# A change to a kernel

A Trainium2 kernel in raw Bass. Each change is traced through the code before it is run; then its result is given, and at the end why.

## The inputs

From the reference program:

~~~python
kernel_name = 'mk_decoder_postln_d2_seqx_r4_80c7e3'
~~~

The reference program's inputs, by name, type and shape:

~~~text
x: float32 [8, 256, 256]
ctx_1024: float32 [8, 120, 256]
L0_attn_kernel: float32 [3, 16, 256, 64]
L0_attn_WO: float32 [1, 1024, 256]
L0_xattn_Wq: float32 [256, 256]
L0_xattn_bq: float32 [256]
L0_xattn_Wk: float32 [256, 256]
L0_xattn_bk: float32 [256]
L0_xattn_Wv: float32 [256, 256]
L0_xattn_bv: float32 [256]
L0_xattn_Wo: float32 [256, 256]
L0_xattn_bo: float32 [256]
L0_ffn_w_gate: float32 [1024, 256]
L0_ffn_w_up: float32 [1024, 256]
L0_ffn_w_down: float32 [256, 1024]
L1_attn_ln1_g: float32 [256]
L1_attn_ln1_b: float32 [256]
L1_attn_ln2_g: float32 [256]
L1_attn_ln2_b: float32 [256]
L1_attn_Wq: float32 [256, 256]
L1_attn_bq: float32 [256]
L1_attn_Wk: float32 [256, 256]
L1_attn_bk: float32 [256]
L1_attn_Wv: float32 [256, 256]
L1_attn_bv: float32 [256]
L1_attn_Wi: float32 [256, 1]
L1_attn_bi: float32 [1]
L1_attn_Wf: float32 [256, 1]
L1_attn_bf: float32 [1]
L1_attn_Wo: float32 [256, 256]
L1_attn_bo: float32 [256]
L1_attn_W1: float32 [256, 768]
L1_attn_b1: float32 [768]
L1_attn_W2: float32 [768, 256]
L1_attn_b2: float32 [256]
L1_xattn_Wq: float32 [256, 256]
L1_xattn_bq: float32 [256]
L1_xattn_Wk1: float32 [256, 256]
L1_xattn_bk1: float32 [256]
L1_xattn_Wk2: float32 [256, 256]
L1_xattn_bk2: float32 [256]
L1_xattn_Wv1: float32 [256, 256]
L1_xattn_bv1: float32 [256]
L1_xattn_Wv2: float32 [256, 256]
L1_xattn_bv2: float32 [256]
L1_xattn_Wo: float32 [256, 256]
L1_xattn_bo: float32 [256]
L1_xattn_g0: float32 [256]
L1_xattn_beta0: float32 [256]
L1_xattn_g1: float32 [256]
L1_xattn_beta1: float32 [256]
L1_ffn_cn_w1: float32 [256, 256]
L1_ffn_cn_b1: float32 [256]
L1_ffn_cn_w2: float32 [256, 128]
L1_ffn_cn_b2: float32 [128]
L1_ffn_cn_w3: float32 [128, 64]
L1_ffn_cn_b3: float32 [64]
L1_ffn_cn_w4: float32 [64, 1]
L1_ffn_cn_b4: float32 [1]
L1_ffn_gc_w1: float32 [256, 128]
L1_ffn_gc_b1: float32 [128]
L1_ffn_gc_w2: float32 [128, 64]
L1_ffn_gc_b2: float32 [64]
L1_ffn_gc_w3: float32 [64, 1]
L1_ffn_gc_b3: float32 [1]
L1_ffn_adaptive_range: float32 [1]
~~~

## The kernel

This version passes the check below. Parts that the changes do not touch are left out, as marked.

~~~python
from contextlib import ExitStack
import concourse.bass as bass
from concourse import mybir
ALU = mybir.AluOpType
ACT = mybir.ActivationFunctionType
AX = mybir.AxisListType
F32 = mybir.dt.float32
BF16 = mybir.dt.bfloat16
P = 128
EPS = 1e-5
MAGIC = 12582912.0
COL_NAMES = ["L0_xattn_bq", "L0_xattn_bk", "L1_attn_ln1_g", "L1_attn_ln1_b", "L1_attn_ln2_g",
# ... lines 13 to 16 left out
             "L1_xattn_g1", "L1_xattn_beta1"]
SCALAR_NAMES = ["L1_attn_bf", "L1_attn_bi", "L1_ffn_cn_b4", "L1_ffn_gc_b3", "L1_ffn_adaptive_range"]
class Signal:
    def __init__(self, sem, per, before=0, stride=1):
        self.sem, self.per, self.before, self.stride = sem, per, before, stride
    def at(self, it, k):
        return it * self.per + self.before + self.stride * (k - 1) + 1
def first_pass(it):
    return isinstance(it, int) and it == 0
def decoder(nc, I, out):
    x = I["x"]
    B, S, D = x.shape
    H, DH0 = I["attn_q"].shape[1:]
    DH = D // H
    KD = D // P
    NB = 2
    M = I["ctx_turned"].shape[3] // NB
    NI = B // NB
    T = NB * S // P
    TS = S // P
    N = NB * S
    J = H * DH0 // P
    HC = P // DH
    F0 = I["ffn_gate"].shape[1]
    F1 = I["L1_attn_W1"].shape[1]
    C0, C1 = F0 // P, F1 // P
# ... lines 43 to 49 stand in the diff
        def sb(name, shape, dt=F32):
            return es.enter_context(nc.sbuf_tensor(name, shape, dt))
        def signal(name, per=1):
            return Signal(es.enter_context(nc.semaphore(name)), per)
        def signals(name, steps, each=1):
            sem = es.enter_context(nc.semaphore(name))
            return {n: Signal(sem, each * len(steps), each * i) for i, n in enumerate(steps)}
        def signal_rounds(name, steps, rounds=1):
            sem = es.enter_context(nc.semaphore(name))
            return [Signal(sem, rounds * len(steps), i, len(steps)) for i in range(len(steps))]
        PS = es.enter_context(nc.psum_tensor("PS", [P, 8, 512], F32))
        def bank(n):
            return PS[:, n, :]
        def bank16(n):
            return PS[:, n, :].bitcast(BF16)
        SCORE_X = (2, 0)
        TOKEN_X = (3, 6)
        WEIGH_X = (6, 6, 6, 1)
        ATTEND = (4, 5, 3, 6)
        SCORE_1 = (3, 4, 5, 6)
        MLP_OUT = (2, 1)
        QUERY_1 = (2, 0)
        BACK, OUT_1 = (0, 3), (1, 4)
        HIDDEN, CROSSED = (2, 6), (1, 0)
        TURN_BANK = {"x1": (0, 1), "h": (0, 1), "m": (0, 1), "x4": (0, 1), "z0": (0, 0), "c0": (1, 0)}
        VALUE_FILL = (7, 6, 7, 7, 7, 7, 7, 7)
# ... lines 76 to 151 left out
        V, Q, K, E, R = 0, 4096, 8192, 12288, 16384
# ... lines 153 to 226 left out
        state = (view(work, E, P, [KD, N]), view(x2_room, 0, P, [KD, N]))
# ... lines 228 to 232 left out
        twist = view(x1_room, 0, P, [NB, KD, S])
# ... lines 234 to 274 left out
        k0_done, k0_kept = signal("k0_done", J), signal("k0_kept", J)
# ... lines 276 to 298 left out
            "h_steps", ("max", "clip", "inverse", "later scale", "scale", "rounding"), T)
        h_q = signal("h_q", T)
        hq_turned, hq_kept = signal("hq_turned", T), signal("hq_kept", T)
        y3_done = signal("y3_done", TS)
        vm_done, vm_kept = signal("vm_done", TS), signal("vm_kept", TS)
        om_done, om_biased, om_kept = signal("om_done", TS), signal("om_biased", TS), signal("om_kept", TS)
        fi_done = signal("fi_done", NB)
        fi_exp, fi_ln = signal_rounds("fi_act_steps", ("exp", "ln"))
        fi_z, fi_abs, fi_min, fi_log, lf_ready, bias_ready = signal_rounds(
            "fi_dve_steps", ("z", "abs z", "min(z, 0)", "log sigmoid", "log f in columns", "bias"))
        frow_done, fcol_done = signal("frow_done", NB), signal("fcol_done")
        expo_done, decay_done = signal("expo_done", NB), signal("decay_done", NB)
        am_done = signal("am_done", T)
        den_done, dinv_done, gated_done = signal("den_done", T), signal("dinv_done", T), signal("gated_done", T)
        xm_done = signal("xm_done", T)
        z1_done, z1_kept, lm_done, mt_done = (signal(n, C1) for n in ("z1_done", "z1_kept", "lm_done", "mt_done"))
        xr_part, xr_done = signal("xr_part"), signal("xr_done")
        y4_done = signal("y4_done", TS)
        GX = NB * KD
        q1_done, q1_kept = signal("q1_done", NB), signal("q1_kept", NB)
        s1_done, m1_done, p1_done = (signal(n, GX * HC) for n in ("s1_done", "m1_done", "p1_done"))
        i1_done, v1p_done, av1_done = (signal(n, 2 * GX) for n in ("i1_done", "v1p_done", "av1_done"))
        o1_kept = signal("o1_kept", GX)
        o1_turned = signal("o1_turned", TS)
        z0g_done = signal("z0g_done", NB)
        y5_done, y5_biased = signal("y5_done", TS), signal("y5_biased", TS)
# ... lines 325 to 337 stand in the diff
        final_turned = signal("final_turned", NB)
        gg1_done, gg2_done, gg3_done = signal_rounds("gg_pe_steps", ("layer 1", "layer 2", "layer 3"), NB)
        gg1_kept, gg2_kept, gg3_tanh = signal_rounds("gg_act_steps", ("gelu 1", "gelu 2", "tanh"), NB)
        base_done = signal("base_done", NB)
        N_CONST = 12
        N_ZEROED = 1
        N_SMALL = 8
        N_COLS = 3
        blk = es.enter_context(nc.Block())
        def by_tile(w, k):
            return w.rearrange("(k p) n -> p k n", k=k)
        def load_x(sp, it):
            if not first_pass(it):
                sp.wait_ge(normed["1"].sem, normed["1"].at(it - 1, NB))
            sp.dma_start(xa[:, :, :], x[it * NB:(it + 1) * NB].rearrange("b (t p) d -> p (b t) d", p=P)).then_inc(x_in.sem, 16)
        def load_x_turned(sp, it):
            if not first_pass(it):
                sp.wait_ge(k0_done.sem, k0_done.at(it - 1, J))
            sp.dma_start(turned_x[:, :, :], I["x_turned"][it]).then_inc(xt_in.sem, 16)
        def load_ctx_turned(sp, it):
            if not first_pass(it):
                sp.wait_ge(k1_done.sem, k1_done.at(it - 1, 2))
            sp.dma_start(ctxt[:, :, :], I["ctx_turned"][it]).then_inc(ctx_in_s.sem, 16)
        def store(sp, it):
            sp.wait_ge(normed["out"].sem, normed["out"].at(it, NB))
            sp.dma_start(out[it * NB:(it + 1) * NB].rearrange("b (t p) d -> p (b t) d", p=P), y[:, :, :]).then_inc(out_sent.sem, 16)
# ... lines 364 to 410 left out
        def _(pe):
# ... lines 412 to 439 left out
            def values0(it, n):
# ... lines 441 to 443 left out
                elif n > 1:
# ... lines 445 to 460 left out
            def keys0(it, j, halves=(0, 1)):
                if 0 in halves:
                    if j == 0:
                        pe.wait_ge(q0_kept.sem, q0_kept.at(it, J))
                    elif j == 3:
                        pe.wait_ge(p1_done.sem, p1_done.at(it - 1, GX * HC))
                    elif j == 7:
                        pe.wait_ge(gg3_tanh.sem, gg3_tanh.at(it - 1, NB))
                    else:
                        pe.wait_ge(k0_kept.sem, k0_kept.at(it, 3 if j == 4 else j))
                for k in halves:
                    mm = pe.matmul(bank(KEY_FILL[j]), wk0[:, k, j * P:(j + 1) * P], turned_x[:, k, :],
                                   start=(k == 0), stop=(k == KD - 1))
                if 1 in halves:
                    mm.then_inc(k0_done.sem, 1)
# ... lines 476 to 492 left out
                    if j < 2:
                        pe.wait_ge(v0_kept.sem, 2 * T - 1 + j)
                    else:
                        pe.wait_ge(q0_kept.sem, j - 1)
                    for k in range(KD):
                        mm = pe.matmul(bank(7 - j % 2), wq0[:, k, j * P:(j + 1) * P], turned_x[:, k, :],
                                       start=(k == 0), stop=(k == KD - 1))
                    mm.then_inc(q0_done.sem, 1)
                pe.wait_ge(got["k0"].sem, 16)
                first_keys0(0)
            def first_keys0(j):
                if j < 2:
                    pe.wait_ge(q0_kept.sem, J - 1 + j)
                else:
                    pe.wait_ge(k0_kept.sem, j - 1)
                for k in range(KD):
                    mm = pe.matmul(bank(7 - j % 2), wk0[:, k, j * P:(j + 1) * P], turned_x[:, k, :],
                                   start=(k == 0), stop=(k == KD - 1))
                mm.then_inc(k0_done.sem, 1)
            def warm():
                pe.wait_ge(ones_ready.sem, 1)
                for n in range(10):
                    pe.matmul(bank(0)[:, 0:P], ones[:, :], ones[:, :], start=True, stop=True)
            def scores0(it, u, last=None):
                j, b = u // NB, u % NB
                if u == 0:
# ... lines 519 to 525 stand in the diff
                    pe.wait_ge(k0_kept.sem, k0_kept.at(it, j + 1))
                for st in range(TS):
                    for hh in range(2):
                        rows = slice(hh * DH0, (hh + 1) * DH0)
                        mm = pe.matmul(bank(2 * (u % 2) + hh)[:, st * S:(st + 1) * S],
                                       q0[rows, j, b * S + st * P:b * S + (st + 1) * P],
                                       k0[rows, j, b, :], start=True, stop=True)
                        if st == TS - 1:
                            mm.then_inc(s0_done.sem, 1)
            def turn0(it, u, last=None):
                pe.wait_ge(n0_done.sem, n0_done.at(it, u + 1))
                if u > 0:
                    pe.wait_ge(t0_kept_v.sem, t0_kept_v.at(it, u))
                    pe.wait_ge(t0_kept_a.sem, t0_kept_a.at(it, u))
                elif last is not None:
                    pe.wait_ge(k0_kept.sem, k0_kept.at(it, J))
                for n in range(2 * TS * TS):
                    hh, tt, st = n // 4, n // 2 % 2, n % 2
                    for half in range(2):
                        rows = slice(64 * half, 64 * (half + 1))
                        mm = pe.transpose(bank(4 + half)[:, n * 64:(n + 1) * 64],
                                          e0[u % 3][rows, st, hh, tt * P:(tt + 1) * P], ident[rows, rows])
                        if n == 2 * TS * TS - 1:
                            mm.then_inc(t0_done.sem, 1)
            def weigh0(it, u, last):
                j, b = u // NB, u % NB
                if u == 0 and last is not None:
                    pe.wait_ge(summed["out"].sem, summed["out"].at(last, NB))
                elif u == 0:
# ... lines 555 to 618 left out
            def scores_x(it, n):
# ... lines 620 to 622 left out
                elif n % 4 == 0:
# ... lines 624 to 641 left out
            def weigh_x(it, m, then=None):
# ... lines 643 to 648 left out
                elif m < NB * KD - 1:
# ... lines 650 to 786 left out
                for kv in range(2):
                    for r in range(HP):
                        mm = pe.matmul(bank(2)[32 * r:32 * r + 32, g % 2 * S:(g % 2 + 1) * S], v1p[:, par, r, kv, :, :], e1[:, par, r, kv, :],
                                       start=(par == 0 and kv == 0), stop=(par == 1 and kv == 1))
                mm.then_inc(av1_done.sem, 1)
            def turn_back(it, b):
                pe.wait_ge(o1_kept.sem, o1_kept.at(it, KD * (b + 1)))
                for ts in range(TS):
                    for c in range(KD):
                        mm = pe.transpose(bank(BACK[b])[:, ts * D + c * P:ts * D + (c + 1) * P],
                                          o1[:, c, b * S + ts * P:b * S + (ts + 1) * P], ident[:, :])
                mm.then_inc(o1_turned.sem, 1)
            def out_1(it, b, halves=(0, 1)):
                pe.wait_ge(kept["z0"].sem, kept["z0"].at(it, b + 1))
                for ts in halves:
                    mm = project_rows(it, turned_a, c_w["Wo"], KD, D, TS * b + ts, OUT_1[b])
                if 1 in halves:
                    mm.then_inc(y5_done.sem, 1)
            def net_1(it, b):
                pe.wait_ge(kept["c0"].sem, kept["c0"].at(it, b + 1))
                project_columns(n_w1, b, HIDDEN[b], turned_a).then_inc(hh1_done.sem, 1)
            def net_1_crossed(it, b, halves=(0, 1)):
                for c in halves:
                    for k, lhs in enumerate((n_w1[:, 0, c * P:(c + 1) * P], n_w1_negated[:, c * P:(c + 1) * P])):
                        mm = pe.matmul(bank(CROSSED[b])[:, c * S:(c + 1) * S], lhs, turned_a[:, KD - 1 - k, b * S:(b + 1) * S],
                                       start=(k == 0), stop=(k == KD - 1))
# ... lines 813 to 834 stand in the diff
                mm.then_inc(gg1_done.sem, 1)
            def global_net_2(it, b):
                pe.wait_ge(gg1_kept.sem, gg1_kept.at(it, b + 1))
                pe.matmul(bank(5)[0:G3, 2 + b:3 + b], g_w2[:, :], gh1[:, b:b + 1], start=True, stop=True).then_inc(gg2_done.sem, 1)
            def global_net_3(it, b):
# ... lines 840 to 877 stand in the diff
                turn_final(it, 0, then)
                net_3(it, 2, 1)
                net_4(it, 2, 1)
            def turn_final(it, b, then=None):
                n = (7, 6)[b]
                pe.wait_ge(st_done[b].sem, st_done[b].at(it, CYCLES))
                if b == 0 and then is not None:
                    pe.wait_ge(k0_kept.sem, k0_kept.at(then, J - 1))
                for ts in range(TS):
                    for c in range(KD):
                        mm = pe.transpose(bank(n)[:, ts * D + c * P:ts * D + (c + 1) * P],
                                          turned_a[:, c, b * S + ts * P:b * S + (ts + 1) * P], ident[:, :])
                mm.then_inc(final_turned.sem, 1)
            def attn0(it, last=None, then=None):
                if last is None:
                    scores0(it, 1)
                    for j in range(1, 6):
                        first_keys0(j)
                    scores0(it, 2)
                    scores0(it, 3)
                    turn0(it, 0)
                    first_keys0(6)
                    first_keys0(7)
                    scores0(it, 4)
                    turn0(it, 1)
                    context0_keys(it)
                    scores0(it, 5)
                else:
                    keys0(it, J - 1, (0,))
                    scores0(it, 1, last)
                    keys0(it, J - 1, (1,))
# ... lines 909 to 1043 left out
            def cross1(it, then=None):
# ... lines 1045 to 1049 left out
                    queries0(then, 6, (1,))
                for n in range(0, GX * HC, 2):
                    scores_1(it, n)
                    if n == 0:
                        turn_normed(it, "x4", xs["4"], 1)
                    if then is not None and n == 2:
                        queries0(then, 7)
                    if n == 4:
                        queries_1(it, 1, (0,))
                    if n == 8:
                        queries_1(it, 1, (1,))
                    if n == 20:
                        turn_back(it, 0)
                    if then is not None and n in (12, 16, 20, 24):
                        keys0(then, (n - 12) // 8, (1 - n // 4 % 2,))
                    if n == 24:
                        turn_normed(it, "z0", aff, 0)
                    if n in (28, 30):
                        out_1(it, 0, ((n - 28) // 2,))
                    if n % HP == 2 and n > HP:
                        weigh_1(it, n // HP - 1)
                weigh_1(it, 2 * GX - 1)
                turn_back(it, 1)
                if then is not None:
                    keys0(then, 2)
                turn_normed(it, "z0", aff, 1)
# ... lines 1076 to 1083 stand in the diff
                ffn0(it, then)
                if first_pass(it):
                    pe.wait_ge(got["attn1"].sem, 16 * (4 + 2 * KD))
                    pe.wait_ge(got["x1"].sem, 16 * 2)
                    pe.wait_ge(got["ffn1"].sem, 16 * 7)
                    pe.wait_ge(small_ready.sem, N_SMALL)
                attn1(it, then)
                cross1(it, then)
                coupled_ffn(it, then)
            warm()
            project_first()
            pe.wait_ge(zeroed.sem, N_ZEROED)
            pe.wait_ge(w_scaled.sem, 1)
            scores0(0, 0)
            one_pass(0, then=1)
            for it in range(1, NI - 1):
                one_pass(it, last=it - 1, then=it + 1)
            one_pass(NI - 1, last=NI - 2)
            turn_final(NI - 1, 1)
        @blk.scalar
        def _(act):
            def keep(it, name, b, scale=None, bias=None):
                n = TURN_BANK[name][b]
                act.wait_ge(turned[name].sem, turned[name].at(it, b + 1))
                if scale is None:
                    op = act.copy(turned_a[:, :, b * S:(b + 1) * S], bank(n).rearrange("p (c s) -> p c s", c=KD))
# ... lines 1110 to 1126 left out
            def keep_k0(it, j):
                act.wait_ge(k0_done.sem, k0_done.at(it, j + 1))
                act.copy(k0[:, j, :, :].rearrange("p b s -> p (b s)"), bank(KEY_FILL[j])).then_inc(k0_kept.sem, 1)
# ... lines 1130 to 1156 left out
            def attn0(it, last=None):
# ... lines 1158 to 1174 left out
                else:
                    exp0(it, 0)
                    exp0(it, 1)
                    keep_k0(it, J - 1)
# ... lines 1179 to 1335 left out
            def cross1(it, then=None):
# ... lines 1337 to 1340 left out
                for n in range(GX * HC):
                    if n == 2:
                        keep(it, "x4", 1)
                    if n == 11:
                        keep_queries(it, 1, QUERY_1[1], q1, col["L1_xattn_bq"], q1_done, q1_kept)
                    m, par, r = n // HP, n // HP % 2, STEP_ROW[n % HP]
                    act.wait_ge(m1_done.sem, m1_done.at(it, n + 1))
                    if n % HP == 0:
                        if m > 1:
                            act.wait_ge(av1_done.sem, av1_done.at(it, m - 1))
                        if m > 1:
                            act.wait_ge(i1_done.sem, i1_done.at(it, m - 1))
                    for kv in range(2):
                        op = act.activation(e1[:, par, r, kv, :], bank(SCORE_1[r])[0:M, kv * S:(kv + 1) * S], ACT.Exp,
                                            bias=nmax1[:, par, r, kv:kv + 1], accum_out=sum1[:, par, r, kv:kv + 1])
                    op.then_inc(p1_done.sem, 1)
                    if then is not None and n == 3:
                        keep_q0(then, 7)
                    if then is not None and n in (18, 26):
                        keep_k0(then, (n - 18) // 8)
                    if n == 25:
                        keep(it, "z0", 0)
                load_table(ACT.Gelu)
                if then is not None:
                    keep_k0(then, 2)
# ... lines 1366 to 1372 stand in the diff
                    act.wait_ge(turned["c0"].sem, turned["c0"].at(it, b + 1))
                    for c in range(KD):
                        op = act.activation(turned_a[:, c, b * S:(b + 1) * S], bank(n)[:, c * S:(c + 1) * S], ACT.Identity,
                                            accum_out=gsum[:, c, b:b + 1])
                    op.then_inc(kept["c0"].sem, 1)
                def gelu_1(r, b):
                    if r == 0:
                        act.wait_ge(hh1_done.sem, hh1_done.at(it, b + 1))
                    else:
                        act.wait_ge(z_plain_done[b].sem, z_plain_done[b].at(it, r))
                    for c in range(KD):
                        op = act.activation(h1[:, c, b * S:(b + 1) * S],
                                            bank(HIDDEN[b])[:, c * S:(c + 1) * S] if r == 0 else z_plain[:, b, c, :], ACT.Gelu,
# ... lines 1386 to 1400 stand in the diff
                    act.wait_ge(gg1_done.sem, gg1_done.at(it, b + 1))
                    act.activation(gh1[:, b:b + 1], bank(5)[:, b:b + 1], ACT.Gelu, scale=1.0 / S, bias=col["L1_ffn_gc_b1"][:, 0:1]
                                   ).then_inc(gg1_kept.sem, 1)
                def global_2(b):
                    act.wait_ge(gg2_done.sem, gg2_done.at(it, b + 1))
                    act.activation(gh2w[:, b, :], bank(5)[0:G3, 2 + b:3 + b].to_broadcast([G3, P]), ACT.Gelu, bias=g_b2[:, 0:1]
                                   ).then_inc(gg2_kept.sem, 1)
                def global_3(b):
                    act.wait_ge(gg3_done.sem, gg3_done.at(it, b + 1))
# ... lines 1410 to 1447 stand in the diff
            act.dma_start(cols[:, :], I["cols"]).then_inc(got["cols"].sem, 16)
            act.dma_start(n_b3[:, :], I["L1_ffn_cn_b3"].rearrange("(p c) -> p c", c=1)).then_inc(got["cols"].sem, 16)
            act.dma_start(g_b2[:, :], I["L1_ffn_gc_b2"].rearrange("(p c) -> p c", c=1)).then_inc(got["cols"].sem, 16)
            act.dma_start(scalars[:, :], I["scalars"].partition_broadcast(P)).then_inc(got["scalars"].sem, 16)
            def one_pass(it, last=None, then=None):
                attn0(it, last)
                cross0(it, then)
                ffn0(it, then)
                if first_pass(it):
                    act.wait_ge(small_ready.sem, N_SMALL)
                attn1(it, then)
                cross1(it, then)
                coupled_ffn(it, then)
            act.wait_ge(got["cols"].sem, 16 * N_COLS)
            keep_first()
            one_pass(0, then=1)
            for it in range(1, NI - 1):
                one_pass(it, last=it - 1, then=it + 1)
            one_pass(NI - 1, last=NI - 2)
        @blk.vector
        def _(dve):
            def norm_stats(it, name, src, b):
                for t in range(TS * b, TS * b + TS):
                    op = dve.bn_stats(stat[:, t, :], src(t))
                op.then_inc(stats[name].sem, 1)
# ... lines 1473 to 1787 left out
            def cross1(it):
# ... lines 1789 to 1855 left out
                    if n % HP == 1 and m:
                        scale_values(m - 1)
                    if n % HP == 3 and par == 0 and m > 1:
                        keep_o1(m // 2 - 1)
                    if n == GX // 2 * HC + 5:
                        stats_z0(0)
                        centre_z0(0)
                    if n == GX // 2 * HC + 7:
                        scale_z0(0)
                sum_z1(0)
                scale_values(2 * GX - 1)
                norm_summed(it, "z1", 0)
                keep_o1(GX - 1)
                centre_z1(0)
                stats_z0(1)
                centre_z0(1)
                scale_z0(1)
                sum_5(0)
                norm_summed(it, "5", 0)
                apply_norm(it, "5", of(res), xs["5"], 0)
                sign_5(0)
                sum_z1(1)
                norm_summed(it, "z1", 1)
                centre_z1(1)
                sum_5(1)
                norm_summed(it, "5", 1)
# ... lines 1882 to 1888 stand in the diff
                                      ).then_inc(base_done.sem, 1)
                    dve.wait_ge(base_done.sem, base_done.at(it, b + 1))
                dve.wait_ge(tf_tanh.sem, tf_tanh.at(it, n))
                dve.tensor_scalar(cpl[:, b, :], tf[:, b, :], reach3[:, 0:1], base[:, b:b + 1], ALU.mult, ALU.add
                                  ).then_inc(cpl_done.sem, 1)
                dve.wait_ge(cpl_done.sem, cpl_done.at(it, n))
            def coupled(b):
                return cpl[:, b, :].unsqueeze(1).to_broadcast([P, KD, S])
            def in_bank(n):
                return bank(n).rearrange("p (c s) -> p c s", c=KD)
            def next_plain(it, r, b):
                if r == 0:
                    dve.wait_ge(crossed_done.sem, crossed_done.at(it, b + 1))
                    plain, crossed = in_bank(HIDDEN[b]), in_bank(CROSSED[b])
                else:
                    dve.wait_ge(z_crossed_done.sem, z_crossed_done.at(it, b + 1))
                    plain, crossed = z_plain[:, b, :, :], z_crossed[:, b, :, :]
                dve.tensor_tensor(z_part[:, b, :, :], crossed, coupled(b), ALU.mult).then_inc(z_part_done[b].sem, 1)
                dve.wait_ge(z_part_done[b].sem, z_part_done[b].at(it, r + 1))
                dve.tensor_tensor(z_plain[:, b, :, :], plain, z_part[:, b, :, :], ALU.add).then_inc(z_plain_done[b].sem, 1)
            def next_crossed(it, b):
                dve.wait_ge(z_plain_done[b].sem, z_plain_done[b].at(it, 1))
                dve.tensor_tensor(z_part[:, b, :, :], in_bank(HIDDEN[b]), coupled(b), ALU.mult).then_inc(w_part_done.sem, 1)
                dve.wait_ge(w_part_done.sem, w_part_done.at(it, b + 1))
                dve.tensor_tensor(z_crossed[:, b, :, :], in_bank(CROSSED[b]), z_part[:, b, :, :], ALU.subtract
                                  ).then_inc(z_crossed_done.sem, 1)
            def next_state(it, r, b):
                old = turned_a if r == 0 else state[r - 1]
                new = state[r] if r < CYCLES - 1 else turned_a
# ... lines 1918 to 1925 stand in the diff
                coupling(it, 0, 0)
# ... lines 1927 to 1943 stand in the diff
                sum_out(it, 0)
                norm_summed(it, "out", 0)
                coupling(it, 2, 1)
                next_state(it, 2, 1)
            def sum_out(it, b):
                dve.wait_ge(final_turned.sem, final_turned.at(it, b + 1))
                final, start = bank((7, 6)[b]).rearrange("p (t d) -> p t d", t=TS), pair(xs["5"], b)
                for lo, hi in ((0, 64), (128, 256)):
                    dve.tensor_tensor(pair(res, b)[:, :, lo:hi], start[:, :, lo:hi], final[:, :, lo:hi], ALU.add)
                dve.scalar_tensor_tensor(out=pair(res, b)[:, :, 64:128], in0=start[:, :, 64:128], scalar=-1.0,
                                         in1=final[:, :, 64:128], op0=ALU.mult, op1=ALU.subtract
                                         ).then_inc(summed["out"].sem, 1)
            dve.memset(vxp[:, :, :, :, :], 0.0)
            dve.memset(v1p[:, :, :, :, :, :], 0.0).then_inc(zeroed.sem, 1)
            dve.wait_ge(zeroed.sem, 1)
            dve.wait_ge(ones_ready.sem, 1)
            dve.wait_ge(const_ready.sem, N_CONST)
            dve.wait_ge(got["cols"].sem, 16 * N_COLS)
            dve.wait_ge(got["scalars"].sem, 16)
            for dst, src, f in ((half_b4, b4, 0.5), (half_gb3, gb3, 0.5), (reach3, reach, 0.3), (reach7, reach, 0.7)):
                dve.tensor_scalar(dst[:, :], src[:, :], f, None, ALU.mult).then_inc(small_ready.sem, 1)
            for i, n in enumerate(("gate", "up", "down")):
                sum_weight(i, n)
            scale_weights()
            dve.wait_ge(w_scaled.sem, 2)
# ... lines 1969 to 2149 left out
~~~

## The check

Each version is built for the chip and then run in the instruction-level simulator with its race detector on. The run must end, and the outputs must be finite and agree with the reference within bounds. A version can fail by a data race, a semaphore race, a deadlock, NaN or inf, wrong values, a read of memory that it has not written, or a refusal by the build. The simulator fills memory that was never written with NaN and refuses most reads of bytes that still belong to an earlier tile.

## Change 1, to the kernel above

~~~diff
--- before.py
+++ after.py
@@ -43,7 +43,6 @@
     G2 = I["L1_ffn_cn_w2"].shape[1]
     G3 = I["L1_ffn_cn_w3"].shape[1]
     CYCLES = 3
-    STEPS = (((0, 0),), ((0, 1), (1, 0)), ((0, 2), (1, 1)), ((1, 2),))
     NC = NB * M
     W0 = 1.0 / (DH0 * DH0 * H)
     with ExitStack() as es:
@@ -325,13 +324,11 @@
         x4b_done, z1g_done = signal("x4b_done"), signal("z1g_done", NB)
         x5_signed = signal("x5_signed", NB)
         CB = CYCLES * NB
-        def in_turn(r, b):
-            return 1 + [step for group in STEPS for step in group].index((b, r))
         hh1_done, hh1_kept, hh2_done, hh2_kept, hh3_done, hh3_kept = (
             signal(n, k) for n, k in (("hh1_done", NB), ("hh1_kept", CB), ("hh2_done", CB), ("hh2_kept", CB), ("hh3_done", CB),
                                       ("hh3_kept", CB)))
-        tf_done, tf_tanh, cpl_done, twist_done = (signal(n, CB) for n in ("tf_done", "tf_tanh", "cpl_done", "twist_done"))
-        st_done = [signal("st_done_%d" % b, CYCLES) for b in range(NB)]
+        tf_done, tf_tanh, cpl_done = (signal(n, CB) for n in ("tf_done", "tf_tanh", "cpl_done"))
+        twist_done, st_done = ([signal("%s_done_%d" % (n, b), CYCLES) for b in range(NB)] for n in ("twist", "state"))
         crossed_done = signal("crossed_done", NB)
         z_part_done, z_plain_done = ([signal("%s_%d" % (n, b), CYCLES - 1) for b in range(NB)] for n in ("z_part", "z_plain"))
         w_part_done, z_crossed_done = signal("w_part_done", NB), signal("z_crossed_done", NB)
@@ -519,7 +516,7 @@
                     pe.wait_ge(q0_kept.sem, q0_kept.at(it, J))
                 elif u == 1:
                     if last is not None:
-                        pe.wait_ge(tf_tanh.sem, tf_tanh.at(last, in_turn(CYCLES - 1, 0)))
+                        pe.wait_ge(tf_tanh.sem, tf_tanh.at(last, CB - 1))
                 else:
                     pe.wait_ge(p0_done.sem, p0_done.at(it, 2 * (u - 1)))
                 if b == 0:
@@ -813,22 +810,24 @@
                 if 1 in halves:
                     mm.then_inc(crossed_done.sem, 1)
             def net_2(it, r, b):
-                pe.wait_ge(hh1_kept.sem, hh1_kept.at(it, in_turn(r, b)))
+                pe.wait_ge(hh1_kept.sem, hh1_kept.at(it, NB * r + b + 1))
                 for k in range(KD):
                     mm = pe.matmul(bank(3 + b)[:, 0:S], n_w2[:, k, :], h1[:, k, b * S:(b + 1) * S],
                                    start=(k == 0), stop=(k == KD - 1))
                 mm.then_inc(hh2_done.sem, 1)
             def net_3(it, r, b):
-                pe.wait_ge(hh2_kept.sem, hh2_kept.at(it, in_turn(r, b)))
+                pe.wait_ge(hh2_kept.sem, hh2_kept.at(it, NB * r + b + 1))
                 pe.matmul(bank(3 + b)[0:G3, S:2 * S], n_w3[:, :], h2[:, b * S:(b + 1) * S], start=True, stop=True
                           ).then_inc(hh3_done.sem, 1)
             def net_4(it, r, b):
-                pe.wait_ge(hh3_kept.sem, hh3_kept.at(it, in_turn(r, b)))
+                pe.wait_ge(hh3_kept.sem, hh3_kept.at(it, NB * r + b + 1))
                 pe.matmul(bank(3 + b)[:, 0:S], n_w4_wide[:, :], h3[:, b * S:(b + 1) * S], start=True, stop=True
                           ).then_inc(tf_done.sem, 1)
             def global_net_1(it, b, then):
                 pe.wait_ge(kept["c0"].sem, kept["c0"].at(it, b + 1))
-                if then is not None:
+                if b > 0:
+                    pe.wait_ge(gg3_tanh.sem, gg3_tanh.at(it, b))
+                elif then is not None:
                     pe.wait_ge(k0_kept.sem, k0_kept.at(then, 4))
                 for k in range(KD):
                     mm = pe.matmul(bank(5)[:, b:b + 1], g_w1[:, k, :], gsum[:, k, b:b + 1], start=(k == 0), stop=(k == KD - 1))
@@ -840,38 +839,46 @@
                 pe.wait_ge(gg2_kept.sem, gg2_kept.at(it, b + 1))
                 pe.matmul(bank(5)[:, 4 + b:5 + b], gh2w[:, b, :], g_w3[:, :], start=True, stop=True).then_inc(gg3_done.sem, 1)
             def coupled_ffn(it, then=None):
-                def first_layer(b):
+                def turn_c0(b):
                     pe.wait_ge(x5_signed.sem, x5_signed.at(it, b + 1))
                     turn(it, "c0", xs["5"], b)
-                    net_1(it, b)
-                    global_net_1(it, b, then)
-                first_layer(0)
+                turn_c0(0)
+                if then is not None:
+                    keys0(then, 4)
+                net_1(it, 0)
+                global_net_1(it, 0, then)
                 net_1_crossed(it, 0)
                 net_2(it, 0, 0)
                 global_net_2(it, 0)
+                turn_c0(1)
                 net_3(it, 0, 0)
                 global_net_3(it, 0)
                 net_4(it, 0, 0)
-                first_layer(1)
-                net_2(it, 1, 0)
+                net_1(it, 1)
+                global_net_1(it, 1, then)
+                net_2(it, 0, 1)
                 net_1_crossed(it, 1)
-                net_2(it, 0, 1)
                 global_net_2(it, 1)
-                net_3(it, 1, 0)
                 net_3(it, 0, 1)
                 global_net_3(it, 1)
+                net_2(it, 1, 0)
+                net_4(it, 0, 1)
+                net_3(it, 1, 0)
+                if then is not None:
+                    keys0(then, 5, (0,))
                 net_4(it, 1, 0)
-                net_4(it, 0, 1)
-                if then is not None:
-                    keys0(then, 5)
+                if then is not None:
+                    keys0(then, 5, (1,))
+                net_2(it, 1, 1)
+                net_3(it, 1, 1)
                 net_2(it, 2, 0)
-                net_2(it, 1, 1)
+                net_4(it, 1, 1)
                 net_3(it, 2, 0)
-                net_3(it, 1, 1)
+                if then is not None:
+                    keys0(then, 6, (0,))
                 net_4(it, 2, 0)
-                net_4(it, 1, 1)
-                if then is not None:
-                    keys0(then, 6)
+                if then is not None:
+                    keys0(then, 6, (1,))
                     pe.wait_ge(z_crossed_done.sem, z_crossed_done.at(it, NB))
                     scores0(then, 0)
                 net_2(it, 2, 1)
@@ -1076,8 +1083,6 @@
                 if then is not None:
                     keys0(then, 3)
                 out_1(it, 1)
-                if then is not None:
-                    keys0(then, 4)
             def one_pass(it, last=None, then=None):
                 attn0(it, last, then)
                 cross0(it, then)
@@ -1366,7 +1371,6 @@
                 keep(it, "z0", 1)
                 if then is not None:
                     keep_k0(then, 3)
-                    keep_k0(then, 4)
             def coupled_ffn(it, then=None):
                 def keep_c0(b):
                     n = TURN_BANK["c0"][b]
@@ -1386,15 +1390,15 @@
                                             bias=col["L1_ffn_cn_b1"][:, c:c + 1])
                     op.then_inc(hh1_kept.sem, 1)
                 def gelu_2(r, b):
-                    act.wait_ge(hh2_done.sem, hh2_done.at(it, in_turn(r, b)))
+                    act.wait_ge(hh2_done.sem, hh2_done.at(it, NB * r + b + 1))
                     act.activation(h2[:, b * S:(b + 1) * S], bank(3 + b)[:, 0:S], ACT.Gelu,
                                    bias=col["L1_ffn_cn_b2"][:, 0:1]).then_inc(hh2_kept.sem, 1)
                 def gelu_3(r, b):
-                    act.wait_ge(hh3_done.sem, hh3_done.at(it, in_turn(r, b)))
+                    act.wait_ge(hh3_done.sem, hh3_done.at(it, NB * r + b + 1))
                     act.activation(h3[:, b * S:(b + 1) * S], bank(3 + b)[0:G3, S:2 * S], ACT.Gelu, bias=n_b3[:, 0:1]
                                    ).then_inc(hh3_kept.sem, 1)
                 def tanh_4(r, b):
-                    act.wait_ge(tf_done.sem, tf_done.at(it, in_turn(r, b)))
+                    act.wait_ge(tf_done.sem, tf_done.at(it, NB * r + b + 1))
                     act.activation(tf[:, b, :], bank(3 + b)[:, 0:S], ACT.Tanh, scale=0.5, bias=half_b4[:, 0:1]
                                    ).then_inc(tf_tanh.sem, 1)
                 def global_1(b):
@@ -1410,38 +1414,40 @@
                     act.activation(gth[:, b:b + 1], bank(5)[:, 4 + b:5 + b], ACT.Tanh, scale=0.5, bias=half_gb3[:, 0:1]
                                    ).then_inc(gg3_tanh.sem, 1)
                 keep_c0(0)
+                if then is not None:
+                    keep_k0(then, 4)
                 gelu_1(0, 0)
                 global_1(0)
                 gelu_2(0, 0)
                 global_2(0)
+                keep_c0(1)
                 gelu_3(0, 0)
                 global_3(0)
                 tanh_4(0, 0)
-                keep_c0(1)
-                gelu_1(1, 0)
                 gelu_1(0, 1)
                 global_1(1)
-                gelu_2(1, 0)
                 gelu_2(0, 1)
                 global_2(1)
-                gelu_3(1, 0)
+                gelu_1(1, 0)
                 gelu_3(0, 1)
                 global_3(1)
+                gelu_2(1, 0)
+                tanh_4(0, 1)
+                gelu_3(1, 0)
                 tanh_4(1, 0)
-                tanh_4(0, 1)
+                gelu_1(1, 1)
                 if then is not None:
                     keep_k0(then, 5)
+                gelu_2(1, 1)
                 gelu_1(2, 0)
-                gelu_1(1, 1)
+                gelu_3(1, 1)
                 gelu_2(2, 0)
-                gelu_2(1, 1)
+                tanh_4(1, 1)
                 gelu_3(2, 0)
-                gelu_3(1, 1)
                 tanh_4(2, 0)
-                tanh_4(1, 1)
+                gelu_1(2, 1)
                 if then is not None:
                     keep_k0(then, 6)
-                gelu_1(2, 1)
                 gelu_2(2, 1)
                 gelu_3(2, 1)
                 tanh_4(2, 1)
@@ -1882,7 +1888,7 @@
                 apply_norm(it, "5", of(res), xs["5"], 1)
                 sign_5(1)
             def coupling(it, r, b):
-                n = in_turn(r, b)
+                n = NB * r + b + 1
                 if r == 0:
                     dve.wait_ge(gg3_tanh.sem, gg3_tanh.at(it, b + 1))
                     dve.tensor_scalar(base[:, b:b + 1], gth[:, b:b + 1], reach7[:, 0:1], 0.1, ALU.mult, ALU.add
@@ -1918,8 +1924,8 @@
                 h = slice(b * S, (b + 1) * S)
                 if r > 0:
                     dve.wait_ge(st_done[b].sem, st_done[b].at(it, r))
-                dve.tensor_tensor(twist[:, b, :, :], old[:, :, h], coupled(b), ALU.mult).then_inc(twist_done.sem, 1)
-                dve.wait_ge(twist_done.sem, twist_done.at(it, in_turn(r, b)))
+                dve.tensor_tensor(twist[:, b, :, :], old[:, :, h], coupled(b), ALU.mult).then_inc(twist_done[b].sem, 1)
+                dve.wait_ge(twist_done[b].sem, twist_done[b].at(it, r + 1))
                 dve.tensor_tensor(new[:, 0, h], old[:, 0, h], twist[:, b, 1, :], ALU.add)
                 dve.tensor_tensor(new[:, 1, h], old[:, 1, h], twist[:, b, 0, :], ALU.subtract).then_inc(st_done[b].sem, 1)
             def coupled_ffn(it, then):
@@ -1927,17 +1933,17 @@
                 next_plain(it, 0, 0)
                 next_crossed(it, 0)
                 next_state(it, 0, 0)
+                coupling(it, 0, 1)
+                next_plain(it, 0, 1)
+                next_crossed(it, 1)
                 coupling(it, 1, 0)
                 next_plain(it, 1, 0)
-                coupling(it, 0, 1)
-                next_plain(it, 0, 1)
+                next_state(it, 0, 1)
                 next_state(it, 1, 0)
-                next_crossed(it, 1)
-                next_state(it, 0, 1)
+                coupling(it, 1, 1)
+                next_plain(it, 1, 1)
                 coupling(it, 2, 0)
                 next_state(it, 2, 0)
-                coupling(it, 1, 1)
-                next_plain(it, 1, 1)
                 next_state(it, 1, 1)
                 if then is not None:
                     max0(then, 0)
~~~

### Trace

1. The hunks in order.
- `STEPS` and `in_turn` go. `twist_done` becomes a list per `b`, beside `st_done`, which is one semaphore more.
- `scores0` for u = 1 (banks 2 and 3) waits for `tf_tanh.at(last, CB - 1)`.
- `net_2`, `net_3` and `net_4` (banks 3 and 4) wait at `NB * r + b + 1`.
- `global_net_1` (bank 5) waits for `gg3_tanh.at(it, b)` when b > 0.
- PE `coupled_ffn` is reordered: `keys0(then, 4)` moves in from `cross1`, keys 5 and 6 are split in halves, and `turn_c0(1)` (bank 0) comes earlier.
- ACT: `keep_k0(then, 4)` moves, the waits are renumbered, the steps are reordered.
- DVE: `coupling` is renumbered, the `twist` wait is per `b`, the steps are reordered.

2. The new number is 00→1, 01→2, 10→3, 11→4, 20→5, 21→6, written as (r, b). Each shared counter must be incremented in that order.
- PE `net_2`: 00, 01, 10, 11, 20, 21. `net_3` and `net_4` give the same list.
- ACT `gelu_1`: 00, 01, 10, 11, 20, 21. `gelu_2`, `gelu_3` and `tanh_4` agree; `tanh_4(1, 1)` stands before `tanh_4(2, 0)`.
- DVE `coupling`: 00, 01, 10, 11, 20, and 21 in the unchanged tail.

Every wait therefore names its own increment.

3. `next_state` runs 00, 01, 10, 20, 11, 21, which is not the numbered order. Would a shared twist counter break? It is no longer shared: b = 0 sees r = 0, 1, 2 and b = 1 the same. `twist_done[b].at(it, r + 1)` is 3·it + r + 1, with `CYCLES` = 3 increments per pass. `st_done[b].at(it, r)` guards the next reuse of `twist[:, b]` and the read of the old state. This closes.

4. `cpl[:, b, :]` on DVE: could a coupling overwrite factors still needed? `coupling(1, 0)` follows state 00. `coupling(1, 1)` follows state 01. `coupling(2, 0)` follows state 10. State 11 runs after `coupling(2, 0)`, but that writes `cpl[:, 0]` only. `coupling(2, 1)` follows state 11. Each twist read has been waited for before the overwrite, so a bare FIFO is not the argument.

5. `z_part` and `z_plain`: `next_crossed` waits for `z_plain_done[b].at(it, 1)` before reusing `z_part`. `next_plain(it, 1, b)` waits for `z_crossed_done.at(it, b + 1)`, and `next_crossed` runs b = 0 then 1. The overwrite of `z_plain` by `next_plain(1, b)` follows `coupling(1, b)`, hence `tanh_4(1, b)`, hence `gelu_1(1, b)`, which reads it. Ordered.

6. Bank 5. ACT now issues `keep_c0(1)` before `global_3(0)`, so `kept["c0"]` at 2 no longer implies that bank 5 has been read. Can `global_net_1(it, 1, …)` collide with the tanh read? The Trainium skill's PSUM page says a TensorE write beside a ScalarE read in one bank and quadrant is an error even in disjoint columns. The new wait is `gg3_tanh.at(it, 1)` = 6·it + 2 + 1 = 6·it + 3. ACT increments gelu 1, gelu 2, tanh for b = 0 and then for b = 1, so value 3 is exactly `global_3(0)`. The added line closes it. For b = 0, `k0_kept.at(then, 4)` still waits for key 3.

7. Banks 3 and 4. Within one (r, b), each net waits for the ACT read before it. Between rounds: `net_2(1, 0)` waits for `hh1_kept` 3, and ACT has `tanh_4(0, 0)` before `gelu_1(1, 0)`. `net_2(1, 1)` waits for 4, and `tanh_4(0, 1)` precedes `gelu_1(1, 1)`. `net_2(2, 0)` waits for 5, after `tanh_4(1, 0)`. `net_2(2, 1)` waits for 6, after `tanh_4(1, 1)`. That also covers `h1`, `h2` and `h3`, and `tf`, since `gelu_1(r, b)` for r > 0 waits on `z_plain_done`, which follows the coupling that read `tf`.

8. Banks 0 and 1. `turn_c0(1)` writes bank 0 earlier than before. Earlier users: z0 for b = 1 was copied out before `out_1(it, 1)` could run (`kept["z0"]`), and `x5_signed` at 2 follows DVE's cross1 chain. `net_1_crossed(1)` writes bank 0 only after `net_1(1)` waited for `kept["c0"]` 2. `net_1_crossed(0)` owns bank 1. `keep_c0(1)` overwrites the b = 1 half of `turned_a`, last read by `out_1(1)`; matmuls complete in program order by the tensor page, so `turned["c0"]` at 2 covers that. `scores0(then, 0)` into banks 0 and 1 still waits for `z_crossed_done` at `NB`. The body of `turn` is left out.

9. `scores0` u = 1 takes banks 2 and 3. `CB - 1` = 5 is `tanh_4(2, 0)`, the last reader of bank 3. Bank 2 was finished with by `next_crossed(0)`, before that `z_crossed_done` wait.

10. Keys. `keys0(then, 4)` waits for `k0_kept` 3, as before; ACT's order stays 2, 3, 4, 5, 6. Key 5 waits for 5 and key 6 for 6. The `KEY_FILL` line is left out, but the waits (3, 5, 6, and `turn_final` at 7) fit one bank for keys 2, 4, 5, 6, namely bank 7. Splitting a key in halves leaves one accumulation open across `net_4`, whose `start=True` clears only bank 3's bits. The second half accumulates properly.

11. Deadlock walk.
- PE `turn_c0(0)`, key 4, `net_1(0)` match ACT `keep_c0(0)`, `keep_k0(4)`, `gelu_1(0, 0)`.
- `net_3(0, 0)` needs `gelu_2(0, 0)`, which stands before `keep_c0(1)`; `keep_c0(1)` needs `turn_c0(1)`, which stands before `net_3(0, 0)`. No cycle.
- `gelu_1(1, 0)` on ACT blocks `gelu_3(0, 1)`: it needs DVE's plain 00, which needs `tanh_4(0, 0)`, `global_3(0)` and `crossed_done` 1, all earlier.
- `net_2(1, 0)` waits on `gelu_1(1, 0)`; `net_4(0, 1)` then on `gelu_3(0, 1)`; `gelu_2(1, 0)` on `net_2(1, 0)`. This advances.
- `gelu_1(1, 1)` needs plain 01, hence `tanh_4(0, 1)` and `crossed_done` 2, both issued earlier. Before it, `tanh_4(1, 0)` needs only `net_4(1, 0)`. `keep_k0(5)` needs key 5's second half, before `net_2(1, 1)`.
- `gelu_1(2, 0)` needs plain 10, after `tanh_4(1, 0)`. `gelu_3(1, 1)` needs `net_3(1, 1)`, placed before `net_2(2, 0)`. `net_4(1, 1)` and `net_3(2, 0)` follow.
- `gelu_1(2, 1)` needs plain 11, after `tanh_4(1, 1)`. `keep_k0(6)` needs key 6, before `net_2(2, 1)`. `turn_final(0)` needs state 20 and `k0_kept` 7, both reachable.

With `then` None, both the key fills and their keeps vanish together.

12. State buffers against the next pass: `state[0]` sits at offset `E` in `work`. DVE still issues `max0(then, 0)` after state 11, the last reader of `state[0]`, so its relation to the next attention is unchanged. Other views over these rooms are left out.

13. No new operand kind appears, and there is one extra semaphore. The riskiest new access is `global_net_1` for b = 1 in bank 5, closed by `gg3_tanh.at(it, b)`. Nothing printed fails; what remains is left-out lines that might use a removed name or assume the old order. The forecast is that the version passes.

Verdict before the run: it passes the check (chance of passing: 88 in 100).

### Result

The version passed the check. It also gave the right result on a Trainium2 chip.

## Why change 1 passed

A near version failed with a data race:

~~~text
PsumBankConflict: PSUM bank conflict (core 0): PE WRITE(PS) and the earlier Activation READ(PS) both use PSUM bank 5, partitions 0-31, and nothing orders them: the earlier instruction is Activation instruction #290 and engine PE is only synchronized with Activation instructions through #289.
Prior Instruction I-6466 : ACT Activation wait:S[gg_pe_steps]>=3 out=[dt.float32@gth_set:[[2, 128], [1, 1]]] in=[dt.float32@PS_set+2564:[[4096, 128], [1, 1]], dt.float32@half_gb3_set:[[1, 128], [1, 1]], 0.5, 0] func=ActivationFunctionType.Tanh  update:S[gg_act_steps]++1
[cut]
~~~

From that version to this one (the hunks that bear on the fault; 7 others are left out):

~~~diff
--- before.py
+++ after.py
@@ -820,14 +817,16 @@
                 mm.then_inc(hh2_done.sem, 1)
             def net_3(it, r, b):
-                pe.wait_ge(hh2_kept.sem, hh2_kept.at(it, in_turn(r, b)))
+                pe.wait_ge(hh2_kept.sem, hh2_kept.at(it, NB * r + b + 1))
                 pe.matmul(bank(3 + b)[0:G3, S:2 * S], n_w3[:, :], h2[:, b * S:(b + 1) * S], start=True, stop=True
                           ).then_inc(hh3_done.sem, 1)
             def net_4(it, r, b):
-                pe.wait_ge(hh3_kept.sem, hh3_kept.at(it, in_turn(r, b)))
+                pe.wait_ge(hh3_kept.sem, hh3_kept.at(it, NB * r + b + 1))
                 pe.matmul(bank(3 + b)[:, 0:S], n_w4_wide[:, :], h3[:, b * S:(b + 1) * S], start=True, stop=True
                           ).then_inc(tf_done.sem, 1)
             def global_net_1(it, b, then):
                 pe.wait_ge(kept["c0"].sem, kept["c0"].at(it, b + 1))
-                if then is not None:
+                if b > 0:
+                    pe.wait_ge(gg3_tanh.sem, gg3_tanh.at(it, b))
+                elif then is not None:
                     pe.wait_ge(k0_kept.sem, k0_kept.at(then, 4))
                 for k in range(KD):
~~~

The rule is on the Trainium skill's PSUM page: a TensorE write and a ScalarE read in the same bank and quadrant must be ordered, even in disjoint columns. The weakest place is bank 5. `keep_c0(1)` now stands before `global_3(0)` on ACT, so `kept["c0"].at(it, 2)` says nothing about the tanh that reads `bank(5)[:, 4 + b:5 + b]`. In the kernel before the change, ACT issued `global_3(0)` first, so that same wait covered it.

The added `pe.wait_ge(gg3_tanh.sem, gg3_tanh.at(it, b))` replaces that cover. For b = 1 it waits for 6·it + 3, the tanh increment of `global_3(0)`.

The near version lacked this line. Its message names a Tanh that waits for `gg_pe_steps` >= 3 and reads `PS_set+2564`, that is bank 5 (2560) column 4, which is `global_3(0)` of the first pass. PE was synchronized through #289 only, likely `gelu_3(0, 0)`, which `net_4(0, 0)` waits for; #290 is the tanh. The message does not print the writing instruction; it is likely the matmul of `global_net_1` for b = 1, whose old waits were `kept["c0"]` and key 3's copy.

The trace in hindsight. Step 6 decided it: it found that `kept["c0"]` at 2 no longer covers the tanh, and recomputed 6·it + 3 for the new wait. The near version's message is that collision. The counts of steps 2, 3 and 9 hold: each shared counter is met in the order 1 to 6, twist and state count per `b`, and `CB - 1` is 5. Step 8 rested on the left-out body of `turn`, step 10 inferred bank 7 from the waits because `KEY_FILL` is left out, and step 12 left other views over the same rooms open. The pass shows that none of these failed under the check.

To carry over. When a copy is moved ahead of another read on the same engine, check each wait on that copy's semaphore for a later PSUM read it used to cover, by bank and not by column.
